# A change to a kernel

A Trainium2 kernel in Tile for eight cores. Each change is traced through the code before it is run; then its result is given, and at the end why.

## The inputs

From the reference program:

~~~python
kernel_name = 'mk_recurrent_d2_jaxref_r8_aeaab0'
~~~

The reference program's inputs, by name, type and shape, before any split over the cores:

~~~text
L0_attn_hidden_states: bfloat16 [2, 512, 256]
L0_attn_Wq: bfloat16 [256, 256]
L0_attn_Wk: bfloat16 [256, 64]
L0_attn_Wv: bfloat16 [256, 64]
L0_attn_Wo: bfloat16 [256, 256]
L0_ffn_w_gate_up: bfloat16 [2048, 256]
L0_ffn_w_down: bfloat16 [256, 1024]
L1_attn_W_in: bfloat16 [768, 256]
L1_attn_b_in: bfloat16 [768]
L1_attn_W_out: bfloat16 [256, 256]
L1_attn_b_out: bfloat16 [256]
L1_ffn_router_w: bfloat16 [256, 8]
L1_ffn_gate_w: bfloat16 [8, 256, 512]
L1_ffn_up_w: bfloat16 [8, 256, 512]
L1_ffn_down_w: bfloat16 [8, 512, 256]
~~~

## The kernel

This version passes the check below.

~~~python
import numpy as np
import ml_dtypes
from concourse import mybir
import concourse.bass as bass
from concourse.libnrt import ArmIdentity
from concourse.kernels.custom_comms.operand import get_peer_info
BF = mybir.dt.bfloat16
F32 = mybir.dt.float32
F16 = mybir.dt.float16
U32 = mybir.dt.uint32
ALU = mybir.AluOpType
AX = mybir.AxisListType
ACTF = mybir.ActivationFunctionType
ENG = mybir.EngineType
THETA = 10000.0
def input_shard_spec():
    return {"L0_attn_hidden_states": ("core_a", None, None)}
def _rank0_routes():
    arms = [ArmIdentity(k, n=512) for k in range(512)]
    at = {(a.node_id_4, a.logical): a for a in arms}
    chip = lambda a: (a.node_id_4, a.logical - a.logical % 8)
    peers = [get_peer_info(a.pa, at[chip(a)].pa) for a in arms]
    total = {}
    for a, p in zip(arms, peers):
        total.setdefault(chip(a), [0, 0])[a.logical % 8 // 4] += 3 * p.peer_dma_mask.bit_count()
    return [(p, total[chip(a)]) for a, p in zip(arms, peers)]
def _tables():
    f0 = 1.0 / THETA ** (np.arange(0, 8, 2, dtype=np.float32) / 8.0)
    pos = np.arange(512, dtype=np.float32)
    ang = pos[:, None] * np.repeat(f0, 2)[None, :]
    sg8 = np.where(np.arange(8) % 2 == 0, -1.0, 1.0)[None, :]
    cs0 = np.concatenate([np.cos(ang), np.ones((512, 8)), np.sin(ang) * sg8], axis=1).astype(np.float32)
    f1 = 1.0 / THETA ** (np.arange(0, 128, 2, dtype=np.float32) / 128.0)
    a1 = pos[:, None] * np.repeat(f1, 2)[None, :]
    c1, s1 = np.cos(a1), np.sin(a1) * np.where(np.arange(128) % 2 == 0, -1.0, 1.0)[None, :]
    own = np.zeros((8, 128, 4 * 128 + 8), np.float32)
    for r in range(8):
        t = slice((r % 4) * 128, (r % 4) * 128 + 128)
        own[r, :, 0:128] = c1[t].T
        own[r, :, 128:256] = s1[t].T
        own[r, :, 256:384] = c1[t]
        own[r, :, 384:512] = s1[t]
        own[r, :, 512 + (r // 4) * 4: 516 + (r // 4) * 4] = 1.0
    cst = np.zeros((128, 128 + 8), np.float32)
    cst[:, 0:128] = np.eye(128)
    cst[:, 128:136] = np.arange(8)[None, :]
    bf = ml_dtypes.bfloat16
    return cs0, own.reshape(8 * 128, 520).astype(bf), cst.astype(bf)
def kernel(tc, ins, outs):
    nc = tc.nc
    V, A, G, T, S = nc.vector, nc.scalar, nc.gpsimd, nc.tensor, nc.sync
    cs0_np, own_np, cst_np = _tables()
    cs0_d = nc.inline_tensor(cs0_np, name="cs0_tab")
    own_d = nc.inline_tensor(own_np, name="own_tab")
    cst_d = nc.inline_tensor(cst_np, name="cst_tab")
    x = ins["L0_attn_hidden_states"][:, :, :].rearrange("b s d -> (b s) d")
    out = outs[0]
    with tc.sbuf_pool(name="c", bufs=1) as cp, tc.sbuf_pool(name="w", bufs=2) as wp, \
            tc.psum_pool(name="ps", bufs=1) as pp, \
            tc.manual_schedule(engines={ENG.PE, ENG.Activation, ENG.DVE, ENG.Pool, ENG.SP}):
        bank = {"S": 4, "T": 3, "mo": 1}
        def ps(tag, shape, dt=F32):
            return pp.tile(shape, dt, name=tag, tag=tag, bufs=bank[tag])
        pidp = T.partition_id()
        dum = cp.tile([128, 8], F32, name="dum")
        V.memset(dum[:], 0.0)
        A.activation(dum[:, 0:4], dum[:, 4:8], ACTF.Exp)
        xb = cp.tile([128, 4, 256], BF, name="xb")
        S.dma_start(out=xb[:], in_=x.rearrange("(a p) d -> p a d", p=128))
        xT = cp.tile([128, 2, 512], BF, name="xT")
        S.dma_start_transpose(out=xT[:], in_=x)
        wkv = cp.tile([128, 2, 160], BF, name="wkv")
        wq = cp.tile([128, 2, 384], BF, name="wq")
        A.dma_start(out=wkv[:, :, 0:64], in_=ins["L0_attn_Wk"].rearrange("(k p) c -> p k c", p=128))
        A.dma_start(out=wkv[:, :, 96:160], in_=ins["L0_attn_Wv"].rearrange("(k p) c -> p k c", p=128))
        A.dma_start(out=wq[:, :, 0:256], in_=ins["L0_attn_Wq"].rearrange("(k p) c -> p k c", p=128))
        cst = cp.tile([128, 136], BF, name="cst")
        S.dma_start(out=cst[:], in_=cst_d[:, :])
        rpk = cp.tile([128, 4, 24], F32, name="rpk")
        S.dma_start(out=rpk[:], in_=cs0_d[:, :].rearrange("(a p) c -> p a c", p=128))
        wguT = cp.tile([128, 2, 2048], BF, name="wguT")
        wgu = ins["L0_ffn_w_gate_up"]
        for c in range(2):
            for g in (0, 1024):
                S.dma_start_transpose(out=wguT[:, :, g + c * 512:g + c * 512 + 512], in_=wgu[g + c * 512:g + c * 512 + 512, :])
        wdT = cp.tile([128, 8, 256], BF, name="wdT")
        S.dma_start_transpose(out=wdT[:], in_=ins["L0_ffn_w_down"][:, :])
        winT = cp.tile([128, 2, 768], BF, name="winT")
        S.dma_start_transpose(out=winT[:], in_=ins["L1_attn_W_in"][:, :])
        woT = cp.tile([128, 2, 256], BF, name="woT")
        S.dma_start_transpose(out=woT[:], in_=ins["L1_attn_W_out"][:, :])
        wo = cp.tile([128, 2, 256], BF, name="wo")
        S.dma_start(out=wo[:], in_=ins["L0_attn_Wo"].rearrange("(k p) c -> p k c", p=128))
        bpad = cp.tile([128, 1024 + 128], BF, name="bpad")
        S.dma_start(out=bpad[:, 0:768], in_=ins["L1_attn_b_in"].rearrange("(o n) -> o n", o=1).broadcast_to([128, 768]))
        S.dma_start(out=bpad[:, 768:1024], in_=ins["L1_attn_b_out"].rearrange("(o n) -> o n", o=1).broadcast_to([128, 256]))
        rw = cp.tile([128, 2, 8], BF, name="rw")
        S.dma_start(out=rw[:], in_=ins["L1_ffn_router_w"].rearrange("(k p) e -> p k e", p=128))
        pids = S.partition_id()
        own = cp.tile([128, 520], BF, name="own")
        S.dma_start(out=own[:], in_=own_d[bass.ds(pids * 128, 128), :])
        gw = [cp.tile([128, 2, 512], BF, name=f"gw{e}") for e in range(8)]
        uw = [cp.tile([128, 2, 512], BF, name=f"uw{e}") for e in range(8)]
        dw = [cp.tile([128, 4, 256], BF, name=f"dw{e}") for e in range(8)]
        for e in range(8):
            S.dma_start(out=gw[e][:], in_=ins["L1_ffn_gate_w"][e].rearrange("(k p) i -> p k i", p=128))
            S.dma_start(out=uw[e][:], in_=ins["L1_ffn_up_w"][e].rearrange("(k p) i -> p k i", p=128))
            S.dma_start(out=dw[e][:], in_=ins["L1_ffn_down_w"][e].rearrange("(k p) i -> p k i", p=128))
        idb = cst[:, 0:128]
        mhalf = cp.tile([128, 4], F32, name="mhalf")
        V.memset(mhalf[:], -0.5)
        meanw = cp.tile([128, 128], BF, name="meanw")
        V.memset(meanw[:], 1.0 / 256)
        zz = cp.tile([128, 512], BF, name="zz")
        V.memset(zz[:], 1.0)
        onesb = cp.tile([128, 128], BF, name="onesb")
        V.memset(onesb[:], 1.0 / 128)
        kx = cp.tile([128, 16, 64], BF, name="kx")
        V.memset(kx[:], 0.0)
        V.memset(kx[:, :, 48:49], 1.0)
        negm = cp.tile([128, 8, 128], BF, name="negm")
        V.memset(negm[:], 0.0)
        qx = cp.tile([128, 2, 4, 2, 64], BF, name="qx")
        G.memset(qx[:], 0.0)
        ve = cp.tile([128, 4, 4, 33], BF, name="ve")
        G.memset(ve[:], 1.0)
        every = [cp.tile([128, 4, 256], BF, name=f"every{h}") for h in range(2)]
        pidv = V.partition_id()
        own_v = pidv % 4
        def warm(n, tag):
            wt = ps(tag, [128, 512])
            for _ in range(n):
                T.matmul(wt[:], lhsT=meanw[:], rhs=zz[:], start=True, stop=True)
        warm(6, "S")
        for w, lo, n in ((wkv, 64, 4), (wq, 256, 16)):
            for o in range(2):
                G.tensor_copy(w[:, :, lo + o:lo + n * 8:2].rearrange("p k (h d) -> p k h d", d=4),
                              w[:, :, 0:n * 16].rearrange("p k (h d) -> p k h d", d=16)[:, :, :, 1 - o:8:2])
        ssq = cp.tile([128, 4], F32, name="ssq")
        for i in range(4):
            sqd = wp.tile([128, 256], BF, name=f"sqd{i % 2}")
            if i % 2:
                A.activation(sqd[:], xb[:, i, :], ACTF.Square, scale=1.0 / 16, accum_out=ssq[:, i:i + 1])
            else:
                V.scalar_tensor_tensor(out=sqd[:], in0=xb[:, i, :], scalar=1.0 / 256, in1=xb[:, i, :], op0=ALU.mult, op1=ALU.mult, accum_out=ssq[:, i:i + 1])
        xo = cp.tile([128, 256], BF, name="xo")
        V.tensor_copy(xo[:].unsqueeze(1), xb[:, bass.ds(own_v, 1), :])
        mps = ps("mo", [128, 4])
        for i in range(4):
            for k in range(2):
                T.matmul(mps[:, i:i + 1], lhsT=xT[:, k, i * 128:(i + 1) * 128], rhs=meanw[:, 0:1], start=k == 0, stop=k == 1)
        csk = ps("S", [128, 160])
        for k in range(2):
            T.matmul(csk[:], lhsT=meanw[:], rhs=wkv[:, k, :], start=k == 0, stop=k == 1)
        kvp = [ps("T", [128, 2, 160]) for _ in range(2)]
        for i in range(4):
            for k in range(2):
                T.matmul(kvp[i // 2][:, i % 2, :], lhsT=xT[:, k, i * 128:(i + 1) * 128], rhs=wkv[:, k, :], start=k == 0, stop=k == 1)
        csq, qps = ps("S", [128, 384]), ps("S", [128, 384])
        for o, z in ((csq, lambda k: meanw[:]), (qps, lambda k: xT[:, k, bass.ds((pidp % 4) * 128, 128)])):
            for vp in range(2):
                for at, lo, n in ((vp * 192, vp * 128, 128), (vp * 192 + 128, 256 + vp * 64, 64)):
                    for k in range(2):
                        T.matmul(o[:, at:at + n], lhsT=z(k), rhs=wq[:, k, lo:lo + n], start=k == 0, stop=k == 1)
        warm(8, "S")
        cs = cp.tile([128, 160], F32, name="cs")
        A.activation(cs[:], csk[:], ACTF.Copy, scale=256.0)
        vr = cp.tile([128, 4, 64], F32, name="vr")
        for i in range(2):
            A.copy(vr[:, i * 2:i * 2 + 2, :], kvp[i][:, :, 96:160])
        cq = cp.tile([128, 384], F32, name="cq")
        A.activation(cq[:], csq[:], ACTF.Copy, scale=256.0)
        sc = cp.tile([128, 4, 2], F32, name="sc")
        rs, nmr = sc[:, :, 0], sc[:, :, 1]
        nm = cp.tile([128, 4], F32, name="nm")
        V.tensor_scalar(out=nm[:], in0=mps[:], scalar1=-1.0, scalar2=None, op0=ALU.mult)
        m2 = cp.tile([128, 4], F32, name="m2")
        V.scalar_tensor_tensor(out=m2[:], in0=nm[:], scalar=-1.0, in1=nm[:], op0=ALU.mult, op1=ALU.mult)
        var = cp.tile([128, 4], F32, name="var")
        V.scalar_tensor_tensor(out=var[:], in0=ssq[:], scalar=1e-5, in1=m2[:], op0=ALU.add, op1=ALU.add)
        G.tensor_tensor(out=rs, in0=var[:], in1=mhalf[:], op=ALU.pow)
        nmo = cp.tile([128, 1], F32, name="nmo")
        V.tensor_copy(nmo[:], nm[:, bass.ds(own_v, 1)])
        kvu = cp.tile([128, 4, 96], F32, name="kvu")
        def fold(i):
            V.scalar_tensor_tensor(out=kvu[:, i, :], in0=cs[:, 0:96], scalar=nm[:, i:i + 1], in1=kvp[i // 2][:, i % 2, 0:96], op0=ALU.mult, op1=ALU.add)
        for i in range(4):
            fold(i)
        rk = cp.tile([128, 4, 24], F32, name="rk")
        V.tensor_tensor(out=rk[:], in0=rpk[:], in1=rs.unsqueeze(2).broadcast_to([128, 4, 24]), op=ALU.mult)
        V.tensor_tensor(out=nmr, in0=nm[:], in1=rs, op=ALU.mult)
        rq = cp.tile([128, 24], F32, name="rq")
        V.tensor_scalar(out=rq[:].unsqueeze(1), in0=rk[:, bass.ds(own_v, 1), :], scalar1=0.25, scalar2=None, op0=ALU.mult)
        own2 = cp.tile([128, 2], F32, name="own2")
        V.tensor_copy(own2[:].unsqueeze(1), sc[:, bass.ds(own_v, 1), :])
        xn = cp.tile([128, 256], F32, name="xn")
        xh = cp.tile([128, 2, 256], BF, name="xh")
        G.tensor_scalar(out=xn[:], in0=xo[:], scalar1=own2[:, 0:1], scalar2=own2[:, 1:2], op0=ALU.mult, op1=ALU.add)
        A.activation(xh[:, 0, :], xo[:], ACTF.Identity, scale=own2[:, 0:1], bias=own2[:, 1:2])
        G.tensor_tensor(out=xh[:, 1, :], in0=xn[:], in1=xh[:, 0, :], op=ALU.subtract)
        xhT = cp.tile([128, 4, 128], BF, name="xhT")
        xhp = ps("mo", [128, 4, 128], BF)
        def xhTr(u):
            for k in range(2):
                T.transpose(xhp[:, u * 2 + k, :], xh[:, u, k * 128:(k + 1) * 128], idb)
            A.copy(xhT[:, u * 2:u * 2 + 2, :], xhp[:, u * 2:u * 2 + 2, :])
        kn = cp.tile([128, 4, 4, 16], F32, name="kn")
        ks = cp.tile([128, 4, 4, 8], F32, name="ks")
        qn = cp.tile([128, 16, 16], F32, name="qn")
        qs = cp.tile([128, 16, 8], F32, name="qs")
        qu = cp.tile([128, 384], F32, name="qu")
        knf = kn[:].rearrange("p t v d -> p (t v) d")
        qxf = qx[:].rearrange("p a j u c -> p (a j) (u c)")
        qv = [qn[:, vp * 8:vp * 8 + 8, :].rearrange("p (u j) d -> p j u d", u=2) for vp in range(2)]
        half = [slice(0, 8), slice(8, 16)]
        def q_fold(vp):
            o = vp * 192
            V.scalar_tensor_tensor(out=qu[:, o:o + 192], in0=cq[:, o:o + 192], scalar=nmo[:], in1=qps[:, o:o + 192], op0=ALU.mult, op1=ALU.add)
        def q_rot(vp, E):
            o, hs = vp * 192, half[vp]
            E.tensor_tensor(out=qn[:, hs, :], in0=qu[:, o:o + 128].rearrange("p (h d) -> p h d", d=16), in1=rq[:, 0:16].unsqueeze(1).broadcast_to([128, 8, 16]), op=ALU.mult)
            E.tensor_tensor(out=qs[:, hs, :], in0=qu[:, o + 128:o + 192].rearrange("p (h d) -> p h d", d=8), in1=rq[:, 16:24].unsqueeze(1).broadcast_to([128, 8, 8]), op=ALU.mult)
        def q_add(vp, E):
            hs = half[vp]
            E.tensor_tensor(out=qn[:, hs, 0:8], in0=qn[:, hs, 0:8], in1=qs[:, hs, :], op=ALU.add)
        def q_lo(vp, E):
            E.tensor_tensor(out=qx[:, vp, :, :, 16:32], in0=qv[vp], in1=qx[:, vp, :, :, 0:16], op=ALU.subtract)
        V.tensor_tensor(out=kn[:], in0=kvu[:, :, 0:64].rearrange("p t (v d) -> p t v d", d=16), in1=rk[:, :, 0:16].unsqueeze(2).broadcast_to([128, 4, 4, 16]), op=ALU.mult)
        V.tensor_tensor(out=ks[:], in0=kvu[:, :, 64:96].rearrange("p t (v d) -> p t v d", d=8), in1=rk[:, :, 16:24].unsqueeze(2).broadcast_to([128, 4, 4, 8]), op=ALU.mult)
        q_fold(0)
        V.tensor_tensor(out=kn[:, :, :, 0:8], in0=kn[:, :, :, 0:8], in1=ks[:], op=ALU.add)
        xhTr(0)
        A.copy(kx[:, :, 0:16], knf)
        xhTr(1)
        G.tensor_copy(kx[:, :, 16:32], kx[:, :, 0:16])
        q_rot(0, V)
        q_add(0, V)
        V.tensor_tensor(out=kx[:, :, 32:48], in0=knf, in1=kx[:, :, 0:16], op=ALU.subtract)
        V.tensor_copy(qx[:, 0, :, :, 0:16], qv[0])
        A.copy(qx[:, 0, :, :, 32:48], qv[0])
        q_lo(0, V)
        q_fold(1)
        q_rot(1, V)
        vn = cp.tile([128, 4, 64], F32, name="vn")
        G.tensor_tensor(out=vn[:], in0=cs[:, 96:160].unsqueeze(1).broadcast_to([128, 4, 64]), in1=nm[:].unsqueeze(2).broadcast_to([128, 4, 64]), op=ALU.mult)
        G.tensor_tensor(out=vn[:], in0=vn[:], in1=vr[:], op=ALU.add)
        G.tensor_tensor(out=vn[:], in0=vn[:], in1=rs.unsqueeze(2).broadcast_to([128, 4, 64]), op=ALU.mult)
        vv = vn[:].rearrange("p t (v d) -> p t v d", v=4)
        G.tensor_copy(ve[:, :, :, 0:16], vv)
        G.tensor_tensor(out=ve[:, :, :, 16:32], in0=vv, in1=ve[:, :, :, 0:16], op=ALU.subtract)
        h0 = cp.tile([128, 2, 8, 128], BF, name="h0")
        fg, fth = {}, {}
        def ffn(c, part=None, quarter=None):
            if (part != 1 and quarter is None) or quarter == 0:
                fg[c] = ps("S" if c > 1 else "T", [128, 4, 128])
            for s in range(4):
                if (part is not None and s // 2 != part) or (quarter is not None and s != quarter):
                    continue
                o = (s // 2) * 1024 + (c * 2 + s % 2) * 128
                for u in range(4):
                    T.matmul(fg[c][:, s, :], lhsT=wguT[:, u % 2, o:o + 128], rhs=xhT[:, u, :], start=u == 0, stop=u == 3)
        def ffn_half(c, u):
            if u == 0:
                fg[c] = ps("T", [128, 4, 128])
            for s in range(4):
                o = (s // 2) * 1024 + (c * 2 + s % 2) * 128
                for k in range(2):
                    T.matmul(fg[c][:, s, :], lhsT=wguT[:, k, o:o + 128], rhs=xhT[:, u * 2 + k, :], start=u + k + s == 0, stop=u + k + s == 5)
        def ffn_act(c):
            th = wp.tile([128, 2, 128], F32, name="th", bufs=4)
            A.activation(th[:], fg[c][:, 0:2, :], ACTF.Tanh, scale=0.5)
            gs = None
            if c < 3:
                gs = wp.tile([128, 2, 128], F32, name="gs", bufs=4)
                A.copy(gs[:], fg[c][:, 0:2, :])
            fth[c] = th, gs
        def ffn_mul(c):
            th, gs = fth[c]
            V.scalar_tensor_tensor(out=th[:], in0=th[:], scalar=1.0, in1=fg[c][:, 2:4, :], op0=ALU.add, op1=ALU.mult)
            hf = wp.tile([128, 2, 128], F32, name="hf")
            cc = slice(c * 2, c * 2 + 2)
            E = G if c < 3 else V
            E.tensor_tensor(out=hf[:], in0=gs[:] if c < 3 else fg[c][:, 0:2, :], in1=th[:], op=ALU.mult)
            G.tensor_copy(h0[:, 0, cc, :], hf[:])
            G.tensor_tensor(out=h0[:, 1, cc, :], in0=hf[:], in1=h0[:, 0, cc, :], op=ALU.subtract)
        kT = cp.tile([128, 2, 512], BF, name="kT")
        kxf = kx[:].rearrange("p (t v) c -> p t (v c)", v=4)
        qT = cp.tile([128, 8, 128], BF, name="qT")
        q2 = cp.tile([128, 8, 128], BF, name="q2")
        atT = cp.tile([128, 2, 2, 128], BF, name="atT")
        rc = cp.tile([128, 16], F32, name="rc")
        af = cp.tile([128, 16, 16], F32, name="af")
        ao = cp.tile([128, 16, 16], F32, name="ao")
        ah = cp.tile([128, 2, 2, 128], BF, name="ah")
        sS, opsT, pT = {}, {}, {}
        mo = [None]
        def strip(u):
            return slice(64 * u, 64 * u + 64)
        def kTr(vp, cp_):
            ktp = ps("S", [128, 512], BF)
            for t in range(4):
                T.transpose(ktp[:, t * 128:(t + 1) * 128], kxf[:, t, vp * 128:(vp + 1) * 128], idb)
            cp_(kT[:, vp, :], ktp[:])
        qtp = {}
        def qTr(vp, cp_):
            qtp[vp] = ps("S", [128, 4, 128], BF)
            for j in range(4):
                T.transpose(qtp[vp][:, j, :], qxf[:, vp * 4 + j, :], idb)
            if cp_ is not None:
                qTc(vp, cp_)
        def qTc(vp, cp_):
            cp_(qT[:, vp * 4:vp * 4 + 4, :], qtp[vp][:])
        def Smm(w):
            if w > 7:
                return
            for u in range(2):
                sS[w, u] = ps("S", [128, 512])
                T.matmul(sS[w, u][:], lhsT=qT[strip(u), w, :], rhs=kT[strip(u), w // 4, :], start=True, stop=True, tile_position=(64 * u, 0))
        def mx(w, u):
            if w > 7:
                return
            V.tensor_reduce(out=negm[:, w, 64 * u + 48:64 * u + 49], in_=sS[w, u][:], axis=AX.X, op=ALU.max, negate=True)
        def aug(w):
            if w > 7:
                return
            if mo[0] is None:
                mo[0] = ps("mo", [128, 512])
            mp = mo[0][:, 384:512] if w < 6 else ps("S", [128, 128])[:]
            T.matmul(mp, lhsT=idb, rhs=qT[:, w, :], start=True, stop=False)
            T.matmul(mp, lhsT=negm[:, w, :], rhs=idb, start=False, stop=True)
            A.copy(q2[:, w, :], mp)
        sT = {}
        def st(w):
            if w > 7:
                return
            sT[w] = [ps("T", [128, 4, 128]) for _ in range(2)]
            for t in range(4):
                for u in range(2):
                    T.matmul(sT[w][u][:, t, :], lhsT=kT[strip(u), w // 4, t * 128:(t + 1) * 128], rhs=q2[strip(u), w, :], start=True, stop=True, tile_position=(64 * u, 0))
        def ex(w, u):
            pT[w, u] = wp.tile([128, 4, 128], F16, name="pT", tag="pT", bufs=6)
            A.activation(pT[w, u][:], sT[w][u][:], ACTF.Exp)
        def pv(w):
            if w < 0:
                return
            vp, j = w // 4, w % 4
            if j == 0:
                opsT[vp] = mo[0][:, 0:264].rearrange("p (h c) -> p h c", c=33)
            if w == 7:
                opsT[2] = ps("S", [128, 2, 33])
            for u in range(2):
                o = opsT[2][:, u, :] if w == 7 else opsT[vp][:, j * 2 + u, :]
                for t in range(4):
                    T.matmul(o, lhsT=pT[w, u][:, t, :], rhs=ve[:, t, vp * 2 + u, :], start=t == 0, stop=t == 3)
        def norm(g):
            vp, j0, j1 = ((0, 0, 4), (1, 0, 3), (1, 3, 4))[g]
            n = (j1 - j0) * 2
            o = opsT[g][:, 0:n, :]
            hs = slice(vp * 8 + j0 * 2, vp * 8 + j1 * 2)
            V.reciprocal(rc[:, hs], o[:, :, 32])
            yield
            V.tensor_reduce(out=ao[:, hs, :], in_=o[:, :, 0:32].rearrange("p h (s d) -> p h d s", s=2), axis=AX.X, op=ALU.add)
            yield
            E = V
            jud = lambda t: t.rearrange("p (u j d) -> p j u d", j=4, d=16)[:, j0:j1]
            avf = jud(af[:, vp * 8:vp * 8 + 8, :].rearrange("p h d -> p (h d)"))
            E.tensor_tensor(out=avf, in0=ao[:, hs, :].rearrange("p (j u) d -> p j u d", u=2), in1=rc[:, hs].rearrange("p (j u) -> p j u", u=2).unsqueeze(3).broadcast_to([128, j1 - j0, 2, 16]), op=ALU.mult)
            yield
            E.tensor_copy(jud(ah[:, vp, 0, :]), avf)
            yield
            E.tensor_tensor(out=jud(ah[:, vp, 1, :]), in0=avf, in1=jud(ah[:, vp, 0, :]), op=ALU.subtract)
            yield
        def normT(vp):
            tp = ps("S", [128, 2, 128], BF)
            for u in range(2):
                T.transpose(tp[:, u, :], ah[:, vp, u, :], idb)
            V.tensor_copy(atT[:, vp], tp[:])
        f0 = [None]
        def down(c):
            if c == 0:
                f0[0] = ps("S", [128, 256])
            for b in (c * 2, c * 2 + 1):
                for u in range(2):
                    T.matmul(f0[0][:], lhsT=h0[:, u, b, :], rhs=wdT[:, b, :], start=u + b == 0, stop=u == 1 and b == 7)
        ffn_half(0, 0)
        kTr(0, A.copy)
        ffn_half(1, 0)
        qTr(0, V.tensor_copy)
        q_add(1, V)
        ffn_half(0, 1)
        ffn_act(0)
        A.copy(qx[:, 1, :, :, 0:16], qv[1])
        q_lo(1, G)
        A.copy(qx[:, 1, :, :, 32:48], qv[1])
        Smm(0)
        Smm(1)
        ffn_half(1, 1)
        ffn_act(1)
        mx(0, 0)
        ffn_mul(0)
        mx(0, 1)
        aug(0)
        kTr(1, A.copy)
        mx(1, 0)
        ffn_mul(1)
        mx(1, 1)
        ffn(2, quarter=0)
        st(0)
        Smm(2)
        ex(0, 0)
        qTr(1, None)
        aug(1)
        qTc(1, A.copy)
        ffn(2, quarter=1)
        quarters = {0: ((2, 2),), 1: ((2, 3),), 2: ((3, 0),), 3: ((3, 1),), 4: ((3, 2),), 5: ((3, 3),)}
        for w in range(8):
            mx(w + 2, 0)
            mx(w + 2, 1)
            if w == 2:
                ffn_mul(2)
            if w:
                ex(w, 0)
                pv(w - 1)
                aug(w + 1)
            for c, q in quarters.get(w, ()):
                ffn(c, quarter=q)
            Smm(w + 3)
            st(w + 1)
            ex(w, 1)
            if w == 1:
                ffn_act(2)
            if w == 4:
                n0 = norm(0)
                next(n0)
                next(n0)
            if w == 5:
                for _ in n0:
                    pass
            if w == 6:
                ffn_act(3)
                ffn_mul(3)
                down(0)
                normT(0)
        down(1)
        pv(7)
        n1, n2 = norm(1), norm(2)
        for n in (n1, n1, n1, n2, n1, n2, n1, n2, n2, n2):
            next(n)
        down(2)
        down(3)
        A.activation(dum[:, 0:4], dum[:, 4:8], ACTF.Silu)
        s0 = ps("S", [128, 256])
        for u in range(2):
            T.matmul(s0[:], lhsT=atT[:, 0, u, :], rhs=wo[:, 0, :], start=u == 0, stop=False)
        g0 = cp.tile([128, 256], F32, name="g0")
        A.activation(g0[:], f0[0][:], ACTF.Silu, scale=0.5)
        normT(1)
        for u in range(2):
            T.matmul(s0[:], lhsT=atT[:, 1, u, :], rhs=wo[:, 1, :], start=False, stop=u == 1)
        warm(10, "S")
        x1 = cp.tile([128, 256], F32, name="x1")
        V.tensor_tensor(out=x1[:], in0=s0[:], in1=g0[:], op=ALU.mult)
        sm1 = cp.tile([128, 1], F32, name="sm1")
        V.scalar_tensor_tensor(out=x1[:], in0=x1[:], scalar=1.0, in1=xo[:], op0=ALU.mult, op1=ALU.add, accum_out=sm1[:])
        sq1 = cp.tile([128, 256], BF, name="sq1")
        ss1 = cp.tile([128, 1], F32, name="ss1")
        A.activation(sq1[:], x1[:], ACTF.Square, scale=1.0 / 16, accum_out=ss1[:])
        nm1 = cp.tile([128, 1], F32, name="nm1")
        V.tensor_scalar(out=nm1[:], in0=sm1[:], scalar1=-1.0 / 256, scalar2=None, op0=ALU.mult)
        m21 = cp.tile([128, 1], F32, name="m21")
        V.tensor_scalar(out=m21[:], in0=nm1[:], scalar1=nm1[:], scalar2=-1e-5, op0=ALU.mult, op1=ALU.add)
        rs1 = cp.tile([128, 1], F32, name="rs1")
        V.tensor_tensor(out=rs1[:], in0=ss1[:], in1=m21[:], op=ALU.subtract)
        G.tensor_tensor(out=rs1[:], in0=rs1[:], in1=mhalf[:, 0:1], op=ALU.pow)
        xn1 = cp.tile([128, 256], BF, name="xn1")
        x1T = cp.tile([128, 2, 128], BF, name="x1T")
        t1 = [ps("S", [128, 128], BF), ps("T", [128, 128], BF)]
        for k in range(2):
            kk = slice(k * 128, k * 128 + 128)
            V.tensor_scalar(out=xn1[:, kk], in0=x1[:, kk], scalar1=nm1[:], scalar2=rs1[:], op0=ALU.add, op1=ALU.mult)
            T.transpose(t1[k][:], xn1[:, kk], idb)
        A.copy(x1T[:, 0, :], t1[0][:])
        V.tensor_copy(x1T[:, 1, :], t1[1][:])
        xnf = cp.tile([128, 256], F32, name="xnf")
        V.tensor_scalar(out=xnf[:], in0=x1[:], scalar1=nm1[:], scalar2=rs1[:], op0=ALU.add, op1=ALU.mult)
        xl1 = cp.tile([128, 256], BF, name="xl1")
        V.tensor_tensor(out=xl1[:], in0=xnf[:], in1=xn1[:], op=ALU.subtract)
        l1T = cp.tile([128, 2, 128], BF, name="l1T")
        acc = cp.tile([128, 256], F32, name="acc")
        mk = cp.tile([128, 8], F32, name="mk")
        gps, ups, hhs = {}, {}, {}
        def GU(e):
            gps[e], ups[e] = ps("S", [128, 4, 128]), ps("T", [128, 4, 128])
            for p, w in ((gps[e], gw[e]), (ups[e], uw[e])):
                for b in range(4):
                    for k in range(2):
                        T.matmul(p[:, b, :], lhsT=w[:, k, b * 128:(b + 1) * 128], rhs=x1T[:, k, :], start=k == 0, stop=k == 1)
            sg = wp.tile([128, 4, 128], BF, name="sg1")
            A.activation(sg[:], gps[e][:], ACTF.Silu)
            hhs[e] = wp.tile([128, 4, 128], BF, name="hh")
            V.tensor_tensor(out=hhs[e][:], in0=ups[e][:], in1=sg[:], op=ALU.mult)
        dop = {}
        def D(e):
            dop[e] = ps("S", [128, 256])
            for b in range(4):
                T.matmul(dop[e][:], lhsT=hhs[e][:, b, :], rhs=dw[e][:, b, :], start=b == 0, stop=b == 3)
        def ACC(e):
            if e == 0:
                V.tensor_scalar(out=acc[:], in0=dop[e][:], scalar1=mk[:, 0:1], scalar2=None, op0=ALU.mult)
            else:
                V.scalar_tensor_tensor(out=acc[:], in0=dop[e][:], scalar=mk[:, e:e + 1], in1=acc[:], op0=ALU.mult, op1=ALU.add)
        for h in range(2):
            G.memset(every[h][:], 0.0)
        GU(0)
        t2 = ps("T", [128, 2, 128], BF)
        for k in range(2):
            T.transpose(t2[:, k, :], xl1[:, k * 128:(k + 1) * 128], idb)
        V.tensor_copy(l1T[:], t2[:])
        kv = ps("mo", [128, 512])
        for k in range(2):
            T.matmul(kv[:], lhsT=x1T[:, k, :], rhs=winT[:, k, 256:768], start=k == 0, stop=False)
        T.matmul(kv[:], lhsT=onesb[:], rhs=bpad[:, 256:768], start=False, stop=True)
        lg = ps("T", [128, 8])
        for u, z in enumerate((x1T, l1T)):
            for k in range(2):
                T.matmul(lg[:], lhsT=z[:, k, :], rhs=rw[:, k, :], start=u + k == 0, stop=u + k == 2)
        lgs = cp.tile([128, 8], F32, name="lgs")
        V.tensor_copy(lgs[:], lg[:])
        mxv = cp.tile([128, 8], F32, name="mxv")
        V.max(out=mxv[:], in_=lgs[:])
        mi = cp.tile([128, 8], U32, name="mi")
        V.max_index(out=mi[:], in_max=mxv[:], in_values=lgs[:])
        mif = cp.tile([128, 1], F32, name="mif")
        V.tensor_copy(mif[:], mi[:, 0:1])
        pr = cp.tile([128, 1], F32, name="pr")
        A.activation(pr[:], mxv[:, 0:1], ACTF.Tanh, scale=0.5)
        ksq = cp.tile([128, 256], BF, name="ksq")
        ss = cp.tile([128, 1], F32, name="ss")
        A.activation(ksq[:], kv[:, 0:256], ACTF.Square, accum_out=ss[:])
        vt = cp.tile([128, 256], BF, name="vt")
        A.copy(vt[:], kv[:, 256:512])
        wb = cp.tile([128, 1], BF, name="wb")
        G.tensor_scalar(out=ss[:], in0=ss[:], scalar1=1e-24, scalar2=None, op0=ALU.max)
        G.tensor_tensor(out=wb[:], in0=ss[:], in1=mhalf[:, 0:1], op=ALU.pow)
        GU(1)
        V.tensor_scalar(out=pr[:], in0=pr[:], scalar1=0.5, scalar2=0.5, op0=ALU.mult, op1=ALU.add)
        V.tensor_scalar(out=mk[:], in0=cst[:, 128:136], scalar1=mif[:], scalar2=pr[:], op0=ALU.is_equal, op1=ALU.mult)
        D(0)
        vs = cp.tile([128, 128], BF, name="vs")
        vc = cp.tile([128, 128], BF, name="vc")
        G.tensor_tensor(out=vs[:], in0=vt[:, 0:128], in1=own[:, 384:512], op=ALU.mult)
        G.tensor_tensor(out=vc[:], in0=vt[:, 0:128], in1=own[:, 256:384], op=ALU.mult)
        p1 = cp.tile([128, 256], BF, name="p1")
        p2 = cp.tile([128, 128], BF, name="p2")
        ACC(0)
        GU(2)
        V.tensor_tensor(out=p1[:, 128:256], in0=kv[:, 128:256], in1=vt[:, 128:256], op=ALU.mult)
        V.tensor_tensor(out=p2[:, 0:128:2], in0=kv[:, 1:128:2], in1=vs[:, 0:128:2], op=ALU.mult)
        V.tensor_tensor(out=p2[:, 1:128:2], in0=kv[:, 0:128:2], in1=vs[:, 1:128:2], op=ALU.mult)
        V.tensor_tensor(out=p1[:, 0:128], in0=kv[:, 0:128], in1=vc[:], op=ALU.mult)
        D(1)
        ACC(1)
        wqs = cp.tile([128, 2, 128], BF, name="wqs")
        G.tensor_copy(wqs[:, :, 0:128:2], winT[:, :, 1:128:2])
        G.tensor_copy(wqs[:, :, 1:128:2], winT[:, :, 0:128:2])
        G.tensor_copy(bpad[:, 1024:1152:2], bpad[:, 1:128:2])
        G.tensor_copy(bpad[:, 1025:1152:2], bpad[:, 0:128:2])
        GU(3)
        D(2)
        aps = ps("mo", [128, 2])
        T.matmul(aps[:, 0:1], lhsT=p1[:, 0:128], rhs=wb[:], start=True, stop=False)
        T.matmul(aps[:, 0:1], lhsT=p2[:], rhs=wb[:], start=False, stop=True)
        T.matmul(aps[:, 1:2], lhsT=p1[:, 128:256], rhs=wb[:], start=True, stop=True)
        am = cp.tile([128, 2], F32, name="am")
        V.tensor_copy(am[:], aps[:])
        aall = cp.tile([128, 8, 2], F32, name="aall")
        with tc.collective(replica_groups=[list(range(8))], shared_outs=[aall[:]], sems=1) as cc:
            (recv,) = cc.sems
            inc = cc.remote_dma_broadcast_einops(aall[:], am[:], remote_sem=recv, repeat="R p f -> S p R f")
            cc.wait_inc(recv, inc, acquire=[aall[:]])
        ACC(2)
        GU(4)
        D(3)
        ACC(3)
        qq = ps("T", [128, 3, 128])
        for i, (w, b) in enumerate(((lambda k: winT[:, k, 0:128], bpad[:, 0:128]), (lambda k: winT[:, k, 128:256], bpad[:, 128:256]), (lambda k: wqs[:, k, :], bpad[:, 1024:1152]))):
            for k in range(2):
                T.matmul(qq[:, i, :], lhsT=w(k), rhs=x1T[:, k, :], start=k == 0, stop=False)
            T.matmul(qq[:, i, :], lhsT=b, rhs=onesb[:], start=False, stop=True)
        qr = cp.tile([128, 2, 128], BF, name="qr")
        qt = cp.tile([128, 2, 128], BF, name="qt")
        V.tensor_tensor(out=qt[:, 0, :], in0=qq[:, 0, :], in1=own[:, 0:128], op=ALU.mult)
        V.tensor_tensor(out=qt[:, 1, :], in0=qq[:, 2, :], in1=own[:, 128:256], op=ALU.mult)
        A.copy(qr[:, 1, :], qq[:, 1, :])
        V.tensor_tensor(out=qr[:, 0, :], in0=qt[:, 0, :], in1=qt[:, 1, :], op=ALU.add)
        asum = cp.tile([128, 2], F32, name="asum")
        atmp = cp.tile([128, 8, 2], F32, name="atmp")
        G.tensor_tensor(out=atmp[:], in0=aall[:], in1=own[:, 512:520].unsqueeze(2).broadcast_to([128, 8, 2]), op=ALU.mult)
        G.tensor_tensor(out=atmp[:, 0:4, :], in0=atmp[:, 0:4, :], in1=atmp[:, 4:8, :], op=ALU.add)
        G.tensor_tensor(out=atmp[:, 0:2, :], in0=atmp[:, 0:2, :], in1=atmp[:, 2:4, :], op=ALU.add)
        G.tensor_tensor(out=asum[:], in0=atmp[:, 0, :], in1=atmp[:, 1, :], op=ALU.add)
        qa = cp.tile([128, 2, 128], BF, name="qa")
        for k in range(2):
            G.tensor_scalar(out=qa[:, k, :], in0=qr[:, k, :], scalar1=asum[:, k:k + 1], scalar2=None, op0=ALU.mult)
        GU(5)
        D(4)
        ACC(4)
        GU(6)
        D(5)
        ACC(5)
        yp = ps("mo", [128, 256])
        T.matmul(yp[:], lhsT=idb, rhs=xn1[:], start=True, stop=False)
        T.matmul(yp[:], lhsT=onesb[:], rhs=bpad[:, 768:1024], start=False, stop=False)
        for k in range(2):
            T.matmul(yp[:], lhsT=qa[:, k, :], rhs=woT[:, k, :], start=False, stop=k == 1)
        D(6)
        ACC(6)
        hl, gl, ul = [], [], []
        for h in range(2):
            gl.append(ps("S", [128, 2, 128]))
            ul.append(ps("T", [128, 2, 128]))
            for p, w in ((gl[h], gw[7]), (ul[h], uw[7])):
                for b in range(2):
                    bb = h * 2 + b
                    for k in range(2):
                        T.matmul(p[:, b, :], lhsT=w[:, k, bb * 128:(bb + 1) * 128], rhs=x1T[:, k, :], start=k == 0, stop=k == 1)
            sg = wp.tile([128, 2, 128], BF, name="sgl")
            A.activation(sg[:], gl[h][:], ACTF.Silu)
            hl.append(wp.tile([128, 2, 128], BF, name="hl"))
            V.tensor_tensor(out=hl[h][:], in0=ul[h][:], in1=sg[:], op=ALU.mult)
            if h == 0:
                base = cp.tile([128, 256], F32, name="base")
                gp = cp.tile([128, 256], F32, name="gp")
                A.activation(gp[:], acc[:], ACTF.Silu)
            bc = slice(h * 128, h * 128 + 128)
            V.tensor_tensor(out=base[:, bc], in0=yp[:, bc], in1=gp[:, bc], op=ALU.mult)
            G.tensor_tensor(out=base[:, bc], in0=base[:, bc], in1=x1[:, bc], op=ALU.add)
        cols = [slice(0, 64), slice(64, 160), slice(160, 256)]
        dl = [ps("S", [128, c.stop - c.start]) for c in cols]
        for h in range(2):
            for c in range(3):
                for b in (h * 2, h * 2 + 1):
                    T.matmul(dl[c][:], lhsT=hl[h][:, b % 2, :], rhs=dw[7][:, b, cols[c]], start=b == 0, stop=b == 3)
        g1 = [cp.tile([128, c.stop - c.start], F32, name=f"g1{c.start}") for c in cols]
        fin = [cp.tile([128, c.stop - c.start], F32, name=f"fin{c.start}") for c in cols]
        res = cp.tile([128, 256], BF, name="res")
        for c in range(3):
            A.activation(g1[c][:], dl[c][:], ACTF.Silu, scale=mk[:, 7:8])
        for c, r in ((0, None), (1, 0), (2, 1), (None, 2)):
            if c is not None:
                V.tensor_tensor(out=fin[c][:], in0=yp[:, cols[c]], in1=g1[c][:], op=ALU.mult)
            if r is not None:
                V.tensor_tensor(out=res[:, cols[r]], in0=fin[r][:], in1=base[:, cols[r]], op=ALU.add)
        to0 = _rank0_routes()
        ov = out.rearrange("b s d -> (b s) d").rearrange("(r p) f -> p r f", p=128)
        A.dma_start(out=ov[:, 0, :], in_=res[:])
        with tc.collective(replica_groups=[list(range(8))], shared_outs=[every[0][:], every[1][:]], sems=2) as cc:
            for arm in tc.SwitchCoreId([ENG.Pool]):
                r = arm.logical % 8
                peer, total = to0[int(arm)]
                for c in range(3):
                    cc.remote_dma(every[r // 4][:, r % 4, cols[c]], res[:, cols[c]], remote_sem=cc.sems[r // 4], pid=peer.peer_pid, routing_id=peer.peer_routing_id, dma_engine_mask=peer.peer_dma_mask)
                if r == 0:
                    for h in range(2):
                        cc.wait_inc(cc.sems[h], total[h], acquire=[every[h][:]])
        S.dma_start(out=ov[:, 1:4, :], in_=every[0][:, 1:4, :])
        S.dma_start(out=ov[:, 4:8, :], in_=every[1][:])
~~~

## The check

Each version is built for the chip and then run in the instruction-level simulator with its race detector on. The run must end, and the outputs must be finite and agree with the reference within bounds. A version can fail by a data race, a semaphore race, a deadlock, NaN or inf, wrong values, a read of memory that it has not written, or a refusal by the build. The simulator fills memory that was never written with NaN and refuses most reads of bytes that still belong to an earlier tile. Tile gives a tile its slot at its first write; tiles of one tag take their slots in the order in which the code first writes them, while other ready work may be reordered; a deadlock over slots is found when the kernel is built. The race detector takes semaphore waits and drains, with what follows from them, as order. Queue order serves between TensorE's matmuls and transposes, except in the row-tile case below; on another engine it does not order a compute instruction's write after an earlier compute instruction's read, whatever the distance. It also counts as data races, when nothing orders them, two engines on one PSUM bank and 32-partition quadrant, reads included; two matmuls from different row tiles of one tiling mode into one bank and quadrant; and two Pool instructions in which different Q7 cores both read or both write the same 16 partitions, the cores being counted from each operand's start partition. A wait on an engine's compute instruction covers its earlier compute instructions. Most reads of SBUF or PSUM bytes last written under another tensor's name are refused, padding included.

## Change 1, to the kernel above

~~~diff
--- before.py
+++ after.py
@@ -410,12 +410,17 @@
         ex(0, 0)
         qTr(1, None)
         aug(1)
-        qTc(1, A.copy)
         ffn(2, quarter=1)
         quarters = {0: ((2, 2),), 1: ((2, 3),), 2: ((3, 0),), 3: ((3, 1),), 4: ((3, 2),), 5: ((3, 3),)}
         for w in range(8):
             mx(w + 2, 0)
+            if w == 4:
+                n0 = norm(0)
+                next(n0)
+                next(n0)
             mx(w + 2, 1)
+            if w == 0:
+                qTc(1, V.tensor_copy)
             if w == 2:
                 ffn_mul(2)
             if w:
@@ -429,32 +434,28 @@
             ex(w, 1)
             if w == 1:
                 ffn_act(2)
-            if w == 4:
-                n0 = norm(0)
-                next(n0)
-                next(n0)
             if w == 5:
                 for _ in n0:
                     pass
             if w == 6:
+                normT(0)
                 ffn_act(3)
                 ffn_mul(3)
                 down(0)
-                normT(0)
         down(1)
         pv(7)
         n1, n2 = norm(1), norm(2)
         for n in (n1, n1, n1, n2, n1, n2, n1, n2, n2, n2):
             next(n)
         down(2)
-        down(3)
         A.activation(dum[:, 0:4], dum[:, 4:8], ACTF.Silu)
         s0 = ps("S", [128, 256])
         for u in range(2):
             T.matmul(s0[:], lhsT=atT[:, 0, u, :], rhs=wo[:, 0, :], start=u == 0, stop=False)
         g0 = cp.tile([128, 256], F32, name="g0")
+        normT(1)
+        down(3)
         A.activation(g0[:], f0[0][:], ACTF.Silu, scale=0.5)
-        normT(1)
         for u in range(2):
             T.matmul(s0[:], lhsT=atT[:, 1, u, :], rhs=wo[:, 1, :], start=False, stop=u == 1)
         warm(10, "S")
~~~

### Trace

1. Hunks in order.
 - Prelude: `qTc(1, A.copy)` is removed. It read `qtp[1]` (tag S, 4 banks) and wrote `qT[:, 4:8, :]`.
 - Loop top: at w == 4, `n0 = norm(0)` and two `next(n0)` now sit between `mx(w + 2, 0)` and `mx(w + 2, 1)`. They read `opsT[0]` (tag mo, 1 bank) and write `rc` and `ao`.
 - Loop top: at w == 0, `qTc(1, V.tensor_copy)` is added after `mx(2, 1)`.
 - Loop end: the old `norm(0)` start after `ex(4, 1)` is removed.
 - w == 6: `normT(0)` moves ahead of `ffn_act(3)`, `ffn_mul(3)` and `down(0)`. It touches one S tile and `atT[:, 0]`.
 - Tail: `normT(1)` and `down(3)` now follow the first half of `s0` and precede the `g0` Silu.

2. Does the later `qTc(1)` starve an S slot or leave `qT` unwritten? From `ffn(2, quarter=0)` on, the S tiles are fg[2], sS[2,0], sS[2,1], qtp[1]: four live. The next S tiles come from `Smm(3)` in trip w=0. By then the Vector code holds `mx(2, 0)`, `mx(2, 1)` and `qTc(1)`, which release sS[2,0], sS[2,1] and qtp[1]. None of them waits for `Smm(3)`, so no cycle forms.

3. The first reader of `qT[:, 4]` is `Smm(4)` in trip w=1; `aug(4)` reads it in w=3. The copy in w=0 comes before both, and Tile derives the semaphore. VectorE may read PSUM and write bf16 to SBUF. This hunk closes.

4. Are all inputs of `norm(0)` present at its new place? `g=0` gives `vp, j0, j1 = 0, 0, 4`, so `n = 8` and `o = opsT[0][:, 0:8, :]`. The first `next` runs `V.reciprocal(rc[:, hs], o[:, :, 32])`. The second reduces `o[:, :, 0:32]`. Both cover heads 0 to 7.

5. Writers are the `pv(w - 1)` calls under `if w:`, with target `opsT[vp][:, j * 2 + u, :]`. Trip w=1 runs `pv(0)`: heads 0, 1. Trip w=2: heads 2, 3. Trip w=3: heads 4, 5. Trip w=4 runs `pv(3)`: heads 6, 7. In the text of trip 4 the order is now `mx(6, 0)`, two `next(n0)`, `mx(6, 1)`, `ex(4, 0)`, `pv(3)`. The reads therefore precede the writer of heads 6 and 7; the removed block stood after it.

6. Could Tile still order the read after `pv(3)`? Tile records dependencies as the instructions are traced, and `tc.manual_schedule` lists both DVE and PE. At the moment of the reciprocal, of the `pv` calls only `pv(0)` to `pv(2)` are recorded as writers. `pv(3)` becomes a write after that read and must wait for it. The read is ordered, on the wrong side, so this is not an unordered pair.

7. What bytes lie in heads 6 and 7? `opsT[0] = mo[0][:, 0:264]` with c=33, so they are fp32 columns 198 to 263, bytes 792 to 1055. Before `pv(3)`, the tile `mo[0]` was written by `aug` in columns 384:512 and by `pv(0..2)` in columns 0 to 197. Nothing else writes 198 to 263 under this tile.

8. The tag mo has one bank. Earlier tiles there are `mps` (16 bytes) and `xhp`, `[128, 4, 128]` BF, 1024 bytes. Head 6's sum at column 230 (byte 920) is last written under `xhp`; head 7's at column 263 (byte 1052) has no writer at all. The reciprocal therefore reads an earlier tile's bytes and never-written bytes. The bank-wide clearing by a `first_mm` matmul clears only written bits, not data, as the Trainium skill's PSUM page says, so no matmul fills these columns.

9. Does a later move break the build first? At w=6 the S tiles are fg[3], the two `aug` tiles for 6 and 7, then `tp`. sS[7,*] are released by `mx(7, *)` in w=5. The `aug` tiles are released by `A.copy`, which precedes this point. `tp` is drained by `V.tensor_copy` ahead of `ffn_mul(3)`, and f0 follows. `ah[:, 0]` is finished in w=5. No slot cycle.

10. Tail: f0, opsT[2], s0 and `tp` make four S tiles, and opsT[2] is already consumed by `n2`. `down(3)` needs h0 from Pool, which waits on nothing later. It still precedes the Silu that reads f0. The open `s0` group holds its own bank while transposes use others. This closes.

11. Weighing: the slot and order checks on the other hunks close, so the build should complete. The certain fault on every schedule is the reciprocal in trip w=4 reading heads 6 and 7 before `pv(3)`. The simulator should refuse that read; NaN would only be its follow-on. Forecast: failure by a read of memory not written under this tile.

Verdict before the run: it reads memory that it has not written, or goes out of bounds (chance of passing: 2 in 100).

### Result

The version read memory that it had not written, or went out of bounds.

~~~text
concourse.bass_interp.WorkerFailure: Worker process crashed during simulation: 1 (exit code 1), 2 (exit code 1), 3 (exit code 1), 4 (exit code 1), 5 (exit code 1), 6 (exit code 1), 7 (exit code 1), 8 (exit code 1)
Worker 1 raised RuntimeError: Attempt to read data for psum tensor mo_436 (id: 18) accessed memory that's potentially conflicting with
- mo_320 (line 63, id: 9)
(The other workers' errors are in this exception's `raised`, and on stderr.)
~~~

## Trying a fix

Step 8 found it, with steps 5 and 6: `mo_436` is `mo[0]`, and `mo_320` the earlier tile in its bank, likely `xhp`. The moved `next(n0)` reads heads 6 and 7 before `pv(3)`. The repair traces `pv(3)` first and keeps `norm(0)` between the two `mx` calls.

~~~diff
--- before.py
+++ after.py
@@ -416,4 +416,5 @@
             mx(w + 2, 0)
             if w == 4:
+                pv(w - 1)
                 n0 = norm(0)
                 next(n0)
@@ -426,5 +427,6 @@
             if w:
                 ex(w, 0)
-                pv(w - 1)
+                if w != 4:
+                    pv(w - 1)
                 aug(w + 1)
             for c, q in quarters.get(w, ()):
~~~

All eight heads are then written before the reciprocal. Only VectorE and ScalarE work stood between the two places of `pv(3)`, so no queue changes its order. The new wait needs `ex(3, 1)`, traced in trip 3; `mx(6, 1)` still precedes `Smm(7)`, which needs its S slots. Both reads of `opsT[0]` precede `pv(4)`, which overwrites it. The remaining risk is a fault in the tail moves that the first one hid; their slot counts close. Chance of passing: 91 in 100.

The patched version passed the check.

The patch cures the fault: `pv(3)` is traced before both reads of `opsT[0]`, and each later trip still issues its own `pv` once. It adds no more order than the data need and gives up no part of the change. `mo_320` is `xhp`: before `mo[0]` only `mps` and `xhp` used the bank, `mps` ends at byte 16, and of the two only `xhp` wrote byte 920. The run passed all the moves together, so it proves none of them alone, and the patched version was not run on a chip.

## Why change 1 failed

The deciding rule comes from the check: most reads of bytes last written under another tensor's name are refused, and the reciprocal's is one of them. Tile takes dependencies in code order, so `pv(3)`, traced later, could only become a writer that waits. Before the change, the block stood after `pv(w - 1)` in the same trip, which protected it. A chip would compute wrong values: nothing recomputes `rc` and `ao`, so heads 6 and 7 would take stale PSUM contents (not run).

The trace in hindsight. The forecast was right. Step 5 decided it by running trips 1 to 4 and placing the two `next(n0)` ahead of `pv(3)`; steps 7 and 8 gave the bytes. Recounted: 6 × 33 = 198, 8 × 33 = 264, 198 + 32 = 230 or byte 920, 231 + 32 = 263 or byte 1052. All agree. `Smm(w + 3)` first needs `qT` index 4 at w=1, and `aug(w + 1)` at w=3, as step 3 has it.

The result settles that the kernel builds, as steps 2 and 9 expected. The patched version keeps the moved `qTc(1, V.tensor_copy)`, `normT(0)`, `normT(1)` and `down(3)`, and also the place of `norm(0)` between the two `mx` calls, so the closings in steps 3, 9 and 10 agree with the passing run. The trace named no second fault, and none showed.

To carry over. When a read of a tile filled piece by piece over loop trips is moved, list which pieces each trip writes and confirm that the writer of every piece the read covers still stands before it in the code.
